# A change to a kernel

A Trainium2 kernel in raw Bass. Each change is traced through the code before it is run; then its result is given, and at the end why.

## The inputs

From the reference program:

~~~python
kernel_name = 'mk_recurrent_d1_jaxref_r8_f4af7a'
~~~

The reference program's inputs, by name, type and shape:

~~~text
L0_attn_x: float32 [4, 256, 512]
L0_attn_wq: float32 [512, 4096]
L0_attn_wk: float32 [512, 1024]
L0_attn_wv: float32 [512, 1024]
L0_attn_wo: float32 [4096, 512]
L0_ffn_w1: int32 [5504, 64]
L0_ffn_s1: float32 [11008]
L0_ffn_w2: int32 [5504, 64]
L0_ffn_s2: float32 [11008]
L0_ffn_w3: int32 [5504, 64]
L0_ffn_s3: float32 [11008]
~~~

## The kernel

This version passes the check below. Parts that the changes do not touch are left out, as marked.

~~~python
from contextlib import ExitStack
import numpy as np
import concourse.bass as bass
from concourse import mybir
B, SEQ, D = 4, 256, 512
HD, NQ, NKV = 128, 32, 8
GH = NQ // NKV
HALF = HD // 2
F = 1376
GROUP = 64
P = 128
TOK = B * SEQ
NT = TOK // P
DT = D // P
IT = 512
FT = -(-F // P)
FR = F - (FT - 1) * P
PK = D // 2
R2 = F * D // 2 // GROUP // P
# ... lines 20 to 25 left out
C_COS, C_SIN, C_MASK, C_ID, C_W = 0, SEQ, 2 * SEQ, 2 * SEQ + 3 * P, 2 * SEQ + 4 * P
def build(nc, x, wq, wk, wv, wo, w1, s1, w2, s2, w3, s3, const, out):
    f32, f32r, i32 = mybir.dt.float32, mybir.dt.float32r, mybir.dt.int32
# ... lines 29 to 34 left out
    w13_v = [w.rearrange("(h r) c -> h (r c)", r=PK // GROUP) for w in (w1, w3)]
    s13_v = [s.rearrange("(h g) -> h g", g=D // GROUP) for s in (s1, s3)]
    w2_v = w2.rearrange("(p r) c -> p (r c)", r=R2)
    s2_v = s2.rearrange("(p g) -> p g", g=2 * R2)
    ctx = ExitStack()
    with ctx:
        def sb(name, shape, dt, at=ctx):
            return at.enter_context(nc.sbuf_tensor(name, shape, dt))
        def sem(name):
            return ctx.enter_context(nc.semaphore(name))
        gate = sb("gate", [P, NT, D], f32)
        cst = sb("cst", [P, C_W], f32)
        cos, sin = cst[:, C_COS:C_COS + SEQ], cst[:, C_SIN:C_SIN + SEQ]
        mask, ident = cst[:, C_MASK:C_MASK + 3 * P], cst[:, C_ID:C_ID + P]
        raw = sb("raw", [P, RING, D], f32)
        xh = sb("xh", [P, DT, TOK], f32r)
# ... lines 51 to 57 stand in the diff
        W13h = sb("W13h", [P, 2, 2, DT, P], f32r, ffn)
        W13l = sb("W13l", [P, 2, 2, DT, P], f32r, ffn)
        NR2 = 11
        packed2 = sb("packed2", [P, 2, NR2 * GROUP], i32, ffn)
        nib2 = sb("nib2", [P, 2, NR2 * GROUP], i32, ffn)
        s2s = sb("s2s", [P, 2 * R2], f32, ffn)
        stat = sb("stat", [P, NT, 6], f32, ffn)
        mv = sb("mv", [P, NT, 2], f32, ffn)
# ... lines 66 to 80 stand in the diff
        swap = sb("swap", [P, 2, IT], f32, main)
        vT = sb("vT", [P, IT], f32, main)
        k = sb("k", [P, 2, IT], f32, main)
        q = sb("q", [P, 2, GH, IT], f32, main)
        probs = sb("probs", [P, 2 * GH, 3 * P], f32, main)
        vh = sb("vh", [P, 2, IT // P, HD], f32r, main)
        vl = sb("vl", [P, 2, IT // P, HD], f32r, main)
# ... lines 88 to 94 left out
        oh = sb("oh", [P, 4, GH, P], f32r, main)
        ol = sb("ol", [P, 4, GH, P], f32r, main)
        woh = sb("woh", [P, GH, D], f32r, main)
        wol = sb("wol", [P, GH, D], f32r, main)
        acc = sb("acc", [P, NT, D], f32, main)
        bank = [ctx.enter_context(nc.psum_tensor(f"bank{i}", [P, 512], f32)) for i in range(8)]
# ... lines 101 to 107 stand in the diff
            sem("zeroed"), sem("stats_done"), sem("mv_done"), sem("ln_small"), sem("std_done"))
# ... lines 109 to 115 stand in the diff
        scores_ps, masked, nmax_done, exp_done, rinv_done, probs_done = (
            sem("scores_ps"), sem("masked"), sem("nmax_done"), sem("exp_done"), sem("rinv_done"),
            sem("probs_done"))
        proj_ps, cos_done, swapped, sin_done, rope_done = (
            sem("proj_ps"), sem("cos_done"), sem("swapped"), sem("sin_done"), sem("rope_done"))
        vT_done, v_ps, vh_done, vl_done = sem("vT_done"), sem("v_ps"), sem("vh_done"), sem("vl_done")
        pT_ps, ph_done, pl_done = sem("pT_ps"), sem("ph_done"), sem("pl_done")
        o_ps, oh_done, ol_done = sem("o_ps"), sem("oh_done"), sem("ol_done")
        y_ps, acc_done = sem("y_ps"), sem("acc_done")
        wh_done, wl_done = sem("wh_done"), sem("wl_done")
        rest_mul, rest_done = sem("rest_mul"), sem("rest_done")
        gated, final = sem("gated"), sem("final")
        def wait(eng, s, value):
            if isinstance(value, int) and value <= 0:
                return
            eng.wait_ge(s, value)
# ... lines 132 to 135 left out
        block = ctx.enter_context(nc.Block())
        def wo_chunk(g, h):
            return CHUNKS * g + (6 + h)
        def in_chunk(g, c):
            return CHUNKS * g + c
        @block.sync
# ... lines 142 to 161 stand in the diff
                r0, r1 = NR2 * i, min(NR2 * i + NR2, R2)
# ... lines 163 to 170 stand in the diff
                src = (wk_v, wv_v)[c][:, :, bass.ds(g * HD, HD)] if c < 2 else \
                    wq_v[:, :, bass.ds(g * (GH * HD) + (c - 2) * HD, HD)]
                s = w if isinstance(w, int) else c + CHUNKS
                sp.dma_start(raw[:, s % RING, :].rearrange("p (t n) -> p t n", t=DT), src) \
                    .then_inc(raw_in[s % RING], 16)
            for c in range(6):
                wait(sp, wl_done, c - RING + 1)
                load_in(c, 0, c)
            def group_loads(g, last):
                for h in range(GH):
                    wait(sp, wl_done, wo_chunk(g, h) - RING + 1)
                    sp.dma_start(raw[:, (6 + h) % RING, :], wo[bass.ds(g * (GH * HD) + h * HD, HD), :]) \
                        .then_inc(raw_in[(6 + h) % RING], 16)
                if not last:
                    for c in range(6):
                        wait(sp, wl_done, in_chunk(g + 1, c) - RING + 1)
                        load_in(None, g + 1, c)
            group_loads(0, False)
            with sp.Fori(1, NKV - 1) as g:
                group_loads(g, False)
            group_loads(NKV - 1, True)
            for t in range(NT + RING):
                if t < NT:
                    if t < RING:
                        sp.wait_ge(wl_done, ALL_W + t - RING + 1)
                    else:
                        sp.wait_ge(rest_done, t - RING + 1)
                    sp.dma_start(raw[:, (ALL_W + t) % RING, :], x_v[:, t, :]).then_inc(raw_in[(ALL_W + t) % RING], 16)
                if t >= RING:
                    sp.wait_ge(final, t - RING + 1)
                    sp.dma_start(out_v[:, t - RING, :], gate[:, t - RING, :]).then_inc(out_done, 16)
# ... lines 202 to 219 stand in the diff
            def flat(ap):
                return ap.rearrange("p t n -> p (t n)")
            def lo_in(g, c):
                w_lo(in_chunk(g, c), c % RING, flat(wih[:, c]), flat(wil[:, c]))
            def lo_wo(g, h):
                w_lo(wo_chunk(g, h), (6 + h) % RING, woh[:, h, :], wol[:, h, :])
            def sin_part(g, bp, c):
# ... lines 227 to 229 left out
                nc.gpsimd.tensor_tensor(v, v, spread(sin.unsqueeze(1), P, 2, SEQ), ALU.mult).then_inc(sin_done, 1)
            pool.wait_ge(ab_ps, 4 * FT)
# ... lines 232 to 235 left out
            def rest(t):
                pool.wait_ge(acc_done, 8 * (NKV - 2) + t + 1)
                pool.wait_ge(gate_done, NT)
                nc.gpsimd.tensor_tensor(acc[:, t, :], acc[:, t, :], gate[:, t, :], ALU.mult).then_inc(rest_mul, 1)
# ... lines 240 to 244 left out
            def step(g, bp, last):
# ... lines 246 to 249 left out
                if not more:
                    for t in range(4, NT):
# ... lines 252 to 271 left out
                step(g, 1, last)
            group(0)
            with pool.Fori(1, NKV - 1) as g:
                group(g)
            group(NKV - 1, True)
        @block.scalar
# ... lines 278 to 325 stand in the diff
            def hi_in(g, c):
                wait(act, proj_ps, cnt(6, g, -1, c + 1))
                w_hi(c % RING, 2 * g + (c // RING + 1), wih[:, c].rearrange("p t n -> p (t n)"))
            def hi_wo(g, h):
                wait(act, y_ps, 8 * g)
                w_hi((6 + h) % RING, 2 * g + ((6 + h) // RING + 1), woh[:, h, :])
            def halves(g, bp, c):
                a = 5 * bp + c
                act.wait_ge(proj_ps, cnt(6, g, bp, (c + 2 if c else 1)))
                wait(act, rope_done, cnt(5, g, bp, c - 1))
                src = PJ_B[(c + 1 if c else 0) % 2]
                nc.scalar.activation(swap[0:HALF, a % 2, :], src[HALF:P, :], ACT.Copy)
                nc.scalar.activation(swap[HALF:P, a % 2, :], src[0:HALF, :], ACT.Copy).then_inc(swapped, 1)
            def v_out(g, bp):
                act.wait_ge(proj_ps, cnt(6, g, bp, 2))
                wait(act, v_ps, cnt(1, g, bp, 0))
                nc.scalar.activation(vT[:, :], PJ_B[1][:, :], ACT.Copy).then_inc(vT_done, 1)
            def v_hi(g, bp, t_bank):
                act.wait_ge(v_ps, cnt(1, g, bp, 1))
                wait(act, o_ps, cnt(4, g, bp, -4))
                nc.scalar.activation(vh[:, bp].rearrange("p t n -> p (t n)"), t_bank[:, :],
                                     ACT.Copy).then_inc(vh_done, 1)
# ... lines 348 to 354 left out
            def p_hi(g, bp, b, r):
                j = 4 * b + r
                act.wait_ge(pT_ps, cnt(6, g, bp, 3 * b + r + 1))
                wait(act, o_ps, cnt(4, g, bp, 2 * b))
                nc.scalar.activation(ph[:, r, :], T_B[(7 * bp + j) % 2][:, :], ACT.Copy).then_inc(ph_done, 1)
            def o_hi(g, bp, j):
                act.wait_ge(o_ps, cnt(4, g, bp, j + 1))
                wait(act, y_ps, cnt(4, g, bp, j - 3))
                nc.scalar.activation(oh[:, j].rearrange("p h n -> p (h n)"), O_B[j % 2][:, :],
# ... lines 364 to 370 stand in the diff
                hi_in(0, c)
            halves(0, 0, 0)
            v_out(0, 0)
            gates(range(4))
            halves(0, 0, 1)
            v_hi(0, 0, T_B[1])
            gates(range(4, NT))
# ... lines 378 to 441 left out
            def group(g, last=False):
                step(g, 0, last)
                step(g, 1, last)
            group(0)
            with act.Fori(1, NKV - 1) as g:
                group(g)
# ... lines 448 to 457 stand in the diff
            for i in range(NT):
                dve.wait_ge(stats_done, i + 1)
                nc.vector.bn_aggr(mv[:, i, :], stat[:, i, :]).then_inc(mv_done, 1)
            dve.wait_ge(mv_done, NT)
            nc.vector.tensor_scalar(std[:, 0, :], mv[:, :, 1], EPS, None, ALU.add).then_inc(ln_small, 1)
# ... lines 463 to 465 left out
            nc.vector.tensor_tensor(std[:, 3, :], std[:, 2, :], std[:, 2, :], ALU.mult).then_inc(ln_small, 1)
            dve.wait_ge(ln_small, 3)
            nc.vector.tensor_tensor(std[:, 1, :], std[:, 3, :], std[:, 0, :], ALU.mult).then_inc(ln_small, 1)
            dve.wait_ge(ln_small, 4)
            nc.vector.tensor_scalar(std[:, 3, :], std[:, 1, :], -0.5, 1.5, ALU.mult, ALU.add).then_inc(ln_small, 1)
# ... lines 471 to 488 stand in the diff
                dve.wait_ge(nib_done, t + 1)
# ... lines 490 to 496 stand in the diff
                                               in1=spread(sc[:, 1].unsqueeze(2), P, GS, GROUP),
                                               op0=ALU.add, op1=ALU.mult).then_inc(W13_done, 1)
            def w13_lo(t, s2_):
                for m in range(2):
                    dve.wait_ge(W13h_done, 2 * t + (m + 1))
# ... lines 502 to 513 stand in the diff
                dve.wait_ge(w2_in[i % 2], 16 * (i // 2 + 1))
                wait(dve, W2_done, i)
                src = packed2[:, i % 2, 0:n * GROUP]
                nc.vector.tensor_scalar(nib2[:, 0, 0:n * GROUP], src, 4, None, ALU.arith_shift_right)
                nc.vector.tensor_scalar(nib2[:, 1, 0:n * GROUP], src, 15, 8, ALU.bitwise_and,
                                        ALU.bitwise_xor).then_inc(nib2_done, 1)
                dve.wait_ge(nib2_done, i + 1)
                nb = [nib2[:, a, 0:n * GROUP].rearrange("p (r c) -> p r c", c=GROUP) for a in range(2)]
                sc = s2s[:, 2 * r0:2 * r1].rearrange("p (r n) -> p n r", n=2)
                nc.vector.tensor_tensor(W2n[:, r0:r1, 0, :], nb[0], spread(sc[:, 0].unsqueeze(2), P, n, GROUP),
                                        ALU.mult)
# ... lines 525 to 579 stand in the diff
                dst = q[:, bp, c - 1, :] if c else k[:, bp, :]
                nc.vector.tensor_tensor(dst.rearrange("p (b n) -> p b n", b=2),
                                        PJ_B[(c + 1 if c else 0) % 2][:, :].rearrange("p (b n) -> p b n", b=2),
                                        spread(cos.unsqueeze(1), P, 2, SEQ), ALU.mult).then_inc(cos_done, 1)
            def rotate(g, bp, c):
# ... lines 585 to 588 left out
            def negate(g, bp, b, h):
                s = 4 * b + h
                dve.wait_ge(masked, cnt(8, g, bp, s + 1))
                nc.vector.tensor_scalar(nmx[:, s, :], mx[:, s, :], -SM, None, ALU.mult).then_inc(nmax_done, 1)
            def masking(g, bp, b, h0):
                wait(dve, pT_ps, cnt(6, g, bp, 3 * b - 3))
                for h in (h0, h0 + 1):
                    s = 4 * b + h
                    dve.wait_ge(scores_ps, cnt(8, g, bp, s + 1))
                    if h > h0:
                        negate(g, bp, b, h0)
                    else:
                        nc.vector.memset(pace[:, s // 2:s // 2 + 1], 0.0)
                    for i, (c0, c1) in enumerate(((0, P), (P, 3 * P))):
                        m = nc.vector.tensor_tensor_reduce(
                            out=probs[:, s, c0:c1], in0=S_B[s % 2][:, c0:c1], in1=mask[:, c0:c1], scale=1.0,
                            scalar=NEG, op0=ALU.add, op1=ALU.max, accum_out=mx[:, s, i:i + 1])
                    m.then_inc(masked, 1)
                negate(g, bp, b, h0 + 1)
            def normalise(g, bp, b, h):
# ... lines 609 to 612 left out
                for i, (c0, c1) in enumerate(((0, P), (P, 3 * P))):
                    m = nc.vector.tensor_scalar(probs[:, s, c0:c1], probs[:, s, c0:c1], rinv[:, s, i:i + 1], None,
                                                ALU.mult)
                m.then_inc(probs_done, 1)
            def p_lo(g, bp, b, r):
                dve.wait_ge(ph_done, cnt(6, g, bp, 3 * b + r + 1))
                nc.vector.tensor_tensor(pl[:, r, :], T_B[(7 * bp + 4 * b + r) % 2][:, :], ph[:, r, :].bitcast(f32),
                                        ALU.subtract).then_inc(pl_done, 1)
            def v_lo(g, bp, t_bank):
                dve.wait_ge(vh_done, cnt(1, g, bp, 1))
                nc.vector.tensor_tensor(vl[:, bp].rearrange("p t n -> p (t n)"), t_bank[:, :],
                                        vh[:, bp].rearrange("p t n -> p (t n)").bitcast(f32),
                                        ALU.subtract).then_inc(vl_done, 1)
            def o_lo(g, bp, j):
                dve.wait_ge(oh_done, cnt(4, g, bp, j + 1))
                nc.vector.tensor_tensor(ol[:, j].rearrange("p h n -> p (h n)"), O_B[j % 2][:, :],
                                        oh[:, j].rearrange("p h n -> p (h n)").bitcast(f32),
                                        ALU.subtract).then_inc(ol_done, 1)
            def accumulate(g, bp, t):
                dve.wait_ge(y_ps, cnt(4, g, bp, t + 1))
                wait(dve, acc_done, cnt(4, g, bp, t - 7))
                a, o = acc[:, 4 * bp + t, :], O_B[t % 2][:, :]
                if isinstance(g, int) and g == 0:
# ... lines 636 to 638 left out
            def finish(bp, t):
# ... lines 640 to 642 left out
                o = gate[:, n, :]
                nc.vector.tensor_tensor(o, O_B[t % 2][:, :], o, ALU.mult).then_inc(acc_done, 1)
                dve.wait_ge(acc_done, 8 * (NKV - 1) + n + 1)
                nc.vector.tensor_tensor(o, o, acc[:, n, :], ALU.add).then_inc(final, 1)
            dve.wait_ge(hl_done, 2 * FT)
            cos_part(0, 0, 0)
            ffn_add(FT // 2)
# ... lines 650 to 656 left out
            dve.wait_ge(const_in, 16)
            masking(0, 0, 0, 0)
            masking(0, 0, 0, 2)
            for h in range(GH):
                normalise(0, 0, 0, h)
            def step(g, bp, last):
# ... lines 663 to 689 left out
                masking(g, bp, 1, 0)
                normalise(g, bp, 1, 0)
                normalise(g, bp, 1, 1)
                masking(g, bp, 1, 2)
# ... lines 694 to 709 left out
                    cos_part(ng, nbp, 4)
                o_lo(g, bp, 2)
                o_lo(g, bp, 3)
                masking(ng, nbp, 0, 0)
                rotate(ng, nbp, 4)
# ... lines 715 to 724 stand in the diff
                    finish(0, 2)
                    for h in range(GH):
                        normalise(ng, nbp, 1, h)
                    return
                accumulate(g, bp, 0)
                masking(ng, nbp, 0, 2)
# ... lines 731 to 741 left out
            with dve.Fori(1, NKV - 1) as g:
# ... lines 743 to 745 left out
        def _(pe):
            def three(out_, pairs, midway=None):
                n = len(pairs)
                for i, (sh, sl, mh, ml) in enumerate(pairs):
                    if midway and i == n // 2:
                        midway()
                    nc.tensor.matmul(out_, sh, mh, start=(i == 0), stop=False)
                    nc.tensor.matmul(out_, sh, ml, start=False, stop=False)
# ... lines 754 to 765 stand in the diff
                    wait(pe, W13l_done, 2 * t + (m - 1))
                    for d in range(DT):
# ... lines 768 to 785 stand in the diff
                                            W2f[:, j * F + t * P:j * F + t * P + rows], ident)
                i.then_inc(W2_ps, 1)
            def w2_mult(u, pair):
# ... lines 789 to 820 stand in the diff
                if c == 3:
                    wait(pe, vT_done, cnt(1, g, bp, 1))
                else:
                    r = {0: -1, 1: 0, 2: 1, 4: 2, 5: 3}[c]
                    wait(pe, cos_done, cnt(5, g, bp, r))
                cols = slice(bp * IT, bp * IT + IT)
                three(PJ_B[c % 2][:, :],
                      [(wih[:, c, d, :], wil[:, c, d, :], xh[:, d, cols], xl[:, d, cols])
                       for d in range(DT)], midway).then_inc(proj_ps, 1)
            def v_turn(g, bp, t_bank):
                pe.wait_ge(vT_done, cnt(1, g, bp, 1))
                for t in range(IT // P):
                    i = nc.tensor.transpose(t_bank[:, t * P:(t + 1) * P], vT[:, t * P:(t + 1) * P], ident)
                i.then_inc(v_ps, 1)
            def scores(g, bp, b, h):
# ... lines 836 to 838 left out
                wait(pe, masked, cnt(8, g, bp, s - 1))
# ... lines 840 to 843 left out
            def p_turn(g, bp, b, r, last):
# ... lines 845 to 852 left out
                else:
                    wait(pe, pl_done, cnt(6, g, bp, {0: -1, 1: 0, 2: 1, 4: 3, 6: 4}[j]))
                    if j == 1:
                        pe.wait_ge(vl_done, cnt(1, g, bp, 1))
                for h in range(GH):
                    i = nc.tensor.transpose(T_B[(7 * bp + j) % 2][:, h * P:(h + 1) * P],
                                            probs[:, 4 * b + h, r * P:(r + 1) * P], ident)
                i.then_inc(pT_ps, 1)
            def attend(g, bp, b, late=False):
                pe.wait_ge(vl_done, cnt(1, g, bp, 1))
                for t in range(2):
                    j = 2 * b + t
                    if b == 0:
                        wait(pe, acc_done, cnt(4, g, bp, t - 1))
# ... lines 867 to 872 left out
                    three(O_B[j % 2][:, :], [(vh[:, bp, 2 * b + kt, :], vl[:, bp, 2 * b + kt, :],
                                              ph[:, r, :], pl[:, r, :]) for r, kt in blocks]).then_inc(o_ps, 1)
            def out_project(g, bp, t, early=False):
                pe.wait_ge(ol_done, cnt(4, g, bp, t + 1 if t > 1 or early else t + 3))
                if t > 1:
                    pe.wait_ge(acc_done, cnt(4, g, bp, t - 1))
                if bp == 0 and t == 0:
                    pe.wait_ge(wl_done, wo_chunk(g, GH - 1) + 1)
                three(O_B[t % 2][:, :], [(oh[:, t, h, :], ol[:, t, h, :], woh[:, h, :], wol[:, h, :])
                                         for h in range(GH)]).then_inc(y_ps, 1)
# ... lines 883 to 889 stand in the diff
                project(0, 0, c)
            for h in range(GH):
                scores(0, 0, 0, h)
            def step(g, bp, last):
                ng, nbp = (g, 1) if bp == 0 else (g + 1, 0)
                more = not (last and bp == 1)
                if not more:
                    p_turn(g, bp, 0, 0, True)
                    p_turn(g, bp, 0, 1, True)
                    out_project(g, 0, 3)
# ... lines 900 to 903 left out
                    out_project(g, bp, 0, True)
                    p_turn(g, bp, 1, 2, True)
                    out_project(g, bp, 1, True)
                    attend(g, bp, 1, True)
                    out_project(g, bp, 2)
                    out_project(g, bp, 3)
# ... lines 910 to 932 left out
                    project(ng, nbp, 5, lambda: p_turn(g, bp, 1, 2, False))
                attend(g, bp, 1)
                if more:
                    scores(ng, nbp, 0, 0)
                    scores(ng, nbp, 0, 1)
# ... lines 938 to 951 stand in the diff
                step(g, 0, last)
                step(g, 1, last)
            group(0)
            with pe.Fori(1, NKV - 1) as g:
                group(g)
# ... lines 957 to 971 left out
def kernel(**inputs):
# ... lines 973 to 982 left out
    args.append(nc.dram_tensor("out_0", (B, SEQ, D), _mybir.dt.float32, kind="ExternalOutput").ap())
# ... lines 984 to 986 left out
~~~

## The check

Each version is built for the chip and then run in the instruction-level simulator with its race detector on. The run must end, and the outputs must be finite and agree with the reference within bounds. A version can fail by a data race, a semaphore race, a deadlock, NaN or inf, wrong values, a read of memory that it has not written, or a refusal by the build. The simulator fills memory that was never written with NaN and refuses most reads of bytes that still belong to an earlier tile. The race detector takes semaphore waits and drains, with what follows from them, as order. Queue order serves between TensorE's matmuls and transposes, except in the row-tile case below; on another engine it does not order a compute instruction's write after an earlier compute instruction's read, whatever the distance. It also counts as data races, when nothing orders them, two engines on one PSUM bank and 32-partition quadrant, reads included; two matmuls from different row tiles of one tiling mode into one bank and quadrant; and two Pool instructions in which different Q7 cores both read or both write the same 16 partitions, the cores being counted from each operand's start partition. A wait on an engine's compute instruction covers its earlier compute instructions. Most reads of SBUF or PSUM bytes last written under another tensor's name are refused, padding included.

## Change 1, to the kernel above

~~~diff
--- before.py
+++ after.py
@@ -51,7 +51,7 @@
         xl = sb("xl", [P, DT, TOK], f32r)
         main = ctx.enter_context(ExitStack())
         ffn = ctx.enter_context(ExitStack())
-        packed = sb("packed", [P, 4, 2, PK], i32, ffn)
+        packed = sb("packed", [P, 2, 2, PK], i32, ffn)
         s13 = sb("s13", [P, FT, 2, D // GROUP], f32, ffn)
         nib = sb("nib", [P, 2, 2 * PK], i32, ffn)
         W13 = sb("W13", [P, 2, 2, D], f32, ffn)
@@ -66,15 +66,15 @@
         std = sb("std", [P, 4, NT], f32, ffn)
         act_h = sb("act_h", [P, 2, IT], f32, ffn)
         early = ffn.enter_context(ExitStack())
+        W2n = sb("W2n", [P, R2, 2, GROUP], f32, early)
         xn = sb("xn", [P, NT, D], f32, early)
-        W2n = sb("W2n", [P, R2, 2, GROUP], f32, early)
         early.close()
-        hid_hl = sb("hid_hl", [P, 2, 2, 2, TOK], f32r, ffn)
-        gap = sb("gap", [P, R2 * 2 * GROUP + NT * D - 8 * TOK], f32, ffn)
+        sb("over_W2n", [P, R2, 2, GROUP], f32, ffn)
+        hh = sb("hh", [P, 2, TOK], f32r, ffn)
+        hl = sb("hl", [P, 2, TOK], f32r, ffn)
+        W2raw = sb("W2raw", [P, 2, D], f32, ffn)
         W2h = sb("W2h", [P, FT, D], f32r, ffn)
         W2l = sb("W2l", [P, FT, D], f32r, ffn)
-        hh = [hid_hl[:, s // 2, 0, s % 2, :] for s in range(4)]
-        hl = [hid_hl[:, s // 2, 1, s % 2, :] for s in range(4)]
         ffn.close()
         wih = sb("wih", [P, 6, DT, P], f32r, main)
         wil = sb("wil", [P, 6, DT, P], f32r, main)
@@ -101,7 +101,7 @@
         S_B, PJ_B, T_B, O_B = bank[0:2], bank[2:4], bank[4:6], bank[6:8]
         const_in, s13_in, s2_in, out_done = sem("const_in"), sem("s13_in"), sem("s2_in"), sem("out_done")
         x_in = [sem(f"x_in{i}") for i in range(4)]
-        w13_in = [sem(f"w13_in{i}") for i in range(4)]
+        w13_in = [sem(f"w13_in{i}") for i in range(2)]
         w2_in = [sem(f"w2_in{i}") for i in range(2)]
         raw_in = [sem(f"raw_in{i}") for i in range(RING)]
         zeroed, stats_done, mv_done, ln_small, std_done = (
@@ -109,7 +109,8 @@
         xn_done, xT_ps, xh_done, xl_done = sem("xn_done"), sem("xT_ps"), sem("xh_done"), sem("xl_done")
         nib_done, W13_done, W13_ps, W13h_done, W13l_done = (
             sem("nib_done"), sem("W13_done"), sem("W13_ps"), sem("W13h_done"), sem("W13l_done"))
-        nib2_done, W2_done, W2_ps, W2h_done = sem("nib2_done"), sem("W2_done"), sem("W2_ps"), sem("W2h_done")
+        nib2_done, W2_done, W2_ps, W2h_done, W2l_done = (
+            sem("nib2_done"), sem("W2_done"), sem("W2_ps"), sem("W2h_done"), sem("W2l_done"))
         ab_ps, silu_done, h_done, hh_done, hl_done = (
             sem("ab_ps"), sem("silu_done"), sem("h_done"), sem("hh_done"), sem("hl_done"))
         ffn_ps, ffn_read, gate_done = sem("ffn_ps"), sem("ffn_read"), sem("gate_done")
@@ -142,20 +143,19 @@
         def _(sp):
             for i in range(4):
                 sp.dma_start(xn[:, 2 * i:2 * i + 2, :], x_v[:, 2 * i:2 * i + 2, :]).then_inc(x_in[i], 16)
-                if i == 0:
-                    sp.dma_start(cst[:, :], const).then_inc(const_in, 16)
+            sp.dma_start(cst[:, :], const).then_inc(const_in, 16)
             def load13(t):
                 rows = P if t < FT - 1 else FR
-                wait(sp, nib_done, t - 3)
+                wait(sp, nib_done, t - 1)
                 for m in range(2):
-                    sp.dma_start(packed[0:rows, t % 4, m, :], w13_v[m][t * P:t * P + rows, :]) \
-                        .then_inc(w13_in[t % 4], 16)
-            sp.wait_ge(zeroed, 2)
+                    sp.dma_start(packed[0:rows, t % 2, m, :], w13_v[m][t * P:t * P + rows, :]) \
+                        .then_inc(w13_in[t % 2], 16)
+            load13(0)
+            sp.wait_ge(zeroed, 1)
             for m in range(2):
                 sp.dma_start(s13[:, 0:FT - 1, m, :],
                              s13_v[m][0:(FT - 1) * P, :].rearrange("(t p) g -> p t g", p=P)).then_inc(s13_in, 16)
                 sp.dma_start(s13[0:FR, FT - 1, m, :], s13_v[m][(FT - 1) * P:F, :]).then_inc(s13_in, 16)
-            load13(0)
             load13(1)
             sp.dma_start(s2s[:, :], s2_v).then_inc(s2_in, 16)
             for i in range(4):
@@ -163,8 +163,9 @@
                 wait(sp, nib2_done, i - 1)
                 sp.dma_start(packed2[:, i % 2, 0:(r1 - r0) * GROUP],
                              w2_v[:, r0 * GROUP:r1 * GROUP]).then_inc(w2_in[i % 2], 16)
-                if i < 2:
-                    load13(2 + i)
+                if i == 1:
+                    load13(2)
+                    load13(3)
             for t in range(4, FT):
                 load13(t)
             def load_in(w, g, c):
@@ -202,18 +203,30 @@
             sp.wait_ge(out_done, 16 * NT)
         @block.gpsimd
         def _(pool):
-            def hid_lo(t, s4):
+            nc.gpsimd.memset(s13[:, FT - 1, :, :], 0.0).then_inc(zeroed, 1)
+            pool.wait_ge(zeroed, 1)
+            nc.gpsimd.memset(W2h[FR:P, FT - 1, :].bitcast(f32), 0.0).then_inc(zeroed, 1)
+            pool.wait_ge(zeroed, 2)
+            nc.gpsimd.memset(W2l[FR:P, FT - 1, :].bitcast(f32), 0.0).then_inc(zeroed, 1)
+            def hid_lo(t, s):
                 for half in range(2):
                     pool.wait_ge(hh_done, 2 * t + (half + 1))
                     cols = slice(half * IT, half * IT + IT)
-                    nc.gpsimd.tensor_tensor(hl[s4][:, cols], act_h[:, half, :], hh[s4][:, cols].bitcast(f32),
+                    nc.gpsimd.tensor_tensor(hl[:, s, cols], act_h[:, half, :], hh[:, s, cols].bitcast(f32),
                                             ALU.subtract).then_inc(hl_done, 1)
-            for t in range(2):
-                hid_lo(t, t)
-            with pool.Fori(0, 2) as v:
-                for j in range(4):
-                    hid_lo(4 * v + (2 + j), (2 + j) % 4)
-            hid_lo(FT - 1, (FT - 1) % 4)
+            hid_lo(0, 0)
+            hid_lo(1, 1)
+            for t in range(FT):
+                rows = P if t < FT - 1 else FR
+                pool.wait_ge(W2h_done, t + 1)
+                nc.gpsimd.tensor_tensor(W2l[0:rows, t, :], W2raw[0:rows, t % 2, :],
+                                        W2h[0:rows, t, :].bitcast(f32), ALU.subtract).then_inc(W2l_done, 1)
+            hid_lo(2, 0)
+            with pool.Fori(0, 3) as v:
+                hid_lo(2 * v + 3, 1)
+                hid_lo(2 * v + 4, 0)
+            hid_lo(9, 1)
+            hid_lo(10, 0)
             def w_lo(w, slot, hi, lo):
                 pool.wait_ge(wh_done, w + 1)
                 nc.gpsimd.tensor_tensor(lo, raw[:, slot, :], hi.bitcast(f32), ALU.subtract).then_inc(wl_done, 1)
@@ -278,48 +291,68 @@
         def _(act):
             act.wait_ge(ln_small, 1)
             nc.scalar.activation(std[:, 1, :], std[:, 0, :], ACT.Sqrt).then_inc(std_done, 1)
-            for i in range(NT):
-                act.wait_ge(xT_ps, i + 1)
-                nc.scalar.activation(xh[:, :, i * P:(i + 1) * P],
-                                     bank[i % 4][:, :].rearrange("p (t n) -> p t n", t=DT),
-                                     ACT.Copy).then_inc(xh_done, 1)
-            def w13_hi(t, s2_):
+            def x_hi(tiles):
+                for i in tiles:
+                    act.wait_ge(xT_ps, i + 1)
+                    nc.scalar.activation(xh[:, :, i * P:(i + 1) * P],
+                                         bank[i][:, :].rearrange("p (t n) -> p t n", t=DT),
+                                         ACT.Copy).then_inc(xh_done, 1)
+            def w13_hi(t, s):
                 for m in range(2):
                     act.wait_ge(W13_ps, 2 * t + (m + 1))
                     wait(act, ab_ps, 4 * t - 4)
-                    nc.scalar.activation(W13h[:, s2_, m].rearrange("p t n -> p (t n)"), bank[m][:, :],
+                    nc.scalar.activation(W13h[:, s, m].rearrange("p t n -> p (t n)"), bank[m][:, :],
                                          ACT.Copy).then_inc(W13h_done, 1)
-            def hidden(t, u, s4):
-                for half in range(2):
-                    act.wait_ge(ab_ps, 4 * t + (2 * half + 1))
-                    wait(act, hl_done, 2 * t + (half - 1))
-                    nc.scalar.activation(act_h[:, half, :], bank[2 + 2 * half][:, :], ACT.Silu) \
-                        .then_inc(silu_done, 1)
-                for half in range(2):
-                    act.wait_ge(h_done, 2 * t + (half + 1))
-                    if not isinstance(u, int) or u:
-                        act.wait_ge(ffn_read, 8 * u + (FT - 8))
-                    nc.scalar.activation(hh[s4][:, half * IT:half * IT + IT], act_h[:, half, :],
-                                         ACT.Copy).then_inc(hh_done, 1)
-            def w2_hi(t):
-                act.wait_ge(W2_ps, t + 1)
-                nc.scalar.activation(W2h[:, t, :].rearrange("h (p j) -> h j p", j=4)[0:(P if t < FT - 1 else FR)],
-                                     bank[6 + t % 2][0:(P if t < FT - 1 else FR), :]
-                                     .rearrange("h (j p) -> h j p", j=4), ACT.Copy).then_inc(W2h_done, 1)
+            def silu(t, half):
+                act.wait_ge(ab_ps, 4 * t + (2 * half + 1))
+                wait(act, hl_done, 2 * t + (half - 1))
+                nc.scalar.activation(act_h[:, half, :], bank[2 + 2 * half][:, :], ACT.Silu).then_inc(silu_done, 1)
+            def hid_hi(t, u, half):
+                act.wait_ge(h_done, 2 * t + (half + 1))
+                wait(act, ffn_read, 8 * u)
+                nc.scalar.activation(hh[:, t % 2 if isinstance(t, int) else odd[0], half * IT:half * IT + IT],
+                                     act_h[:, half, :], ACT.Copy).then_inc(hh_done, 1)
+            odd = [0]
+            def hidden(t, u, s, turn_next=True):
+                odd[0] = s
+                silu(t, 0)
+                hid_hi(t, u, 0)
+                silu(t, 1)
+                if turn_next:
+                    w13_hi(t + 1, 1 - s)
+                hid_hi(t, u, 1)
+            def w2_split(tiles):
+                for t in tiles:
+                    rows = P if t < FT - 1 else FR
+                    act.wait_ge(W2_ps, t + 1)
+                    wait(act, W2l_done, t - 1)
+                    src = bank[6 + t % 2][0:rows, :].rearrange("h (j p) -> h j p", j=4)
+                    nc.scalar.activation(W2raw[0:rows, t % 2, :].rearrange("h (p j) -> h j p", j=4), src, ACT.Copy)
+                    nc.scalar.activation(W2h[0:rows, t, :].rearrange("h (p j) -> h j p", j=4), src,
+                                         ACT.Copy).then_inc(W2h_done, 1)
+            act.wait_ge(zeroed, 3)
+            x_hi(range(4))
             w13_hi(0, 0)
+            silu(0, 0)
+            x_hi(range(4, NT))
+            hid_hi(0, 0, 0)
+            silu(0, 1)
             w13_hi(1, 1)
-            hidden(0, 0, 0)
-            for t in range(6):
-                w2_hi(t)
-            w13_hi(2, 0)
+            hid_hi(0, 0, 1)
             hidden(1, 0, 1)
-            for t in range(6, FT):
-                w2_hi(t)
-            with act.Fori(0, 2) as v:
-                for j in range(4):
-                    w13_hi(4 * v + (3 + j), (3 + j) % 2)
-                    hidden(4 * v + (2 + j), 2 * v + (1 + j // 2), (2 + j) % 4)
-            hidden(FT - 1, FT // 2, (FT - 1) % 4)
+            silu(2, 0)
+            w2_split(range(4))
+            silu(2, 1)
+            w2_split(range(4, 6))
+            w13_hi(3, 1)
+            w2_split(range(6, FT))
+            hid_hi(2, 1, 0)
+            hid_hi(2, 1, 1)
+            with act.Fori(0, 3) as v:
+                hidden(2 * v + 3, v + 1, 1)
+                hidden(2 * v + 4, v + 2, 0)
+            hidden(9, 4, 1)
+            hidden(10, 5, 0, False)
             def w_hi(slot, use, hi):
                 act.wait_ge(raw_in[slot], 16 * use)
                 nc.scalar.activation(hi, raw[:, slot, :], ACT.Copy).then_inc(wh_done, 1)
@@ -364,7 +397,7 @@
                                      ACT.Copy).then_inc(oh_done, 1)
             def gates(tiles):
                 for t in tiles:
-                    act.wait_ge(ffn_read, FT + 5 * NT + t + 1)
+                    act.wait_ge(ffn_read, 5 * NT + t + 1)
                     nc.scalar.activation(gate[:, t, :], gate[:, t, :], ACT.Silu).then_inc(gate_done, 1)
             act.wait_ge(ab_ps, 4 * FT)
             for c in range(6):
@@ -448,10 +481,6 @@
             group(NKV - 1, True)
         @block.vector
         def _(dve):
-            nc.vector.memset(s13[:, FT - 1, :, :], 0.0).then_inc(zeroed, 1)
-            nc.vector.memset(packed[:, (FT - 1) % 4, :, :], 0).then_inc(zeroed, 1)
-            nc.vector.memset(W2h[FR:P, FT - 1, :].bitcast(f32), 0.0).then_inc(zeroed, 1)
-            nc.vector.memset(W2l[FR:P, FT - 1, :].bitcast(f32), 0.0).then_inc(zeroed, 1)
             for i in range(NT):
                 dve.wait_ge(x_in[i // 2], 16)
                 nc.vector.bn_stats(stat[:, i, :], xn[:, i, :]).then_inc(stats_done, 1)
@@ -471,18 +500,18 @@
             dve.wait_ge(ln_small, 5)
             nc.vector.tensor_tensor(std[:, 1, :], std[:, 3, :], std[:, 2, :], ALU.mult).then_inc(ln_small, 1)
             dve.wait_ge(ln_small, 6)
-            for i in range(NT):
+            def norm(i):
                 nc.vector.tensor_scalar(xn[:, i, :], xn[:, i, :], mv[:, i, 0:1], std[:, 1, i:i + 1],
                                         ALU.subtract, ALU.mult).then_inc(xn_done, 1)
             def x_lo(i):
                 dve.wait_ge(xh_done, i + 1)
                 cols = slice(i * P, (i + 1) * P)
-                nc.vector.tensor_tensor(xl[:, :, cols], bank[i % 4][:, :].rearrange("p (t n) -> p t n", t=DT),
+                nc.vector.tensor_tensor(xl[:, :, cols], bank[i][:, :].rearrange("p (t n) -> p t n", t=DT),
                                         xh[:, :, cols].bitcast(f32), ALU.subtract).then_inc(xl_done, 1)
-            def dequant13(t, s4, use):
-                dve.wait_ge(w13_in[s4], 32 * use)
+            def dequant13(t, s, use):
+                dve.wait_ge(w13_in[s], 32 * use)
                 wait(dve, W13_done, t)
-                src = packed[:, s4].rearrange("p m c -> p (m c)")
+                src = packed[:, s].rearrange("p m c -> p (m c)")
                 nc.vector.tensor_scalar(nib[:, 0, :], src, 4, None, ALU.arith_shift_right)
                 nc.vector.tensor_scalar(nib[:, 1, :], src, 15, 8, ALU.bitwise_and, ALU.bitwise_xor) \
                     .then_inc(nib_done, 1)
@@ -490,7 +519,7 @@
                 wait(dve, W13_ps, 2 * t - 2)
                 n = [nib[:, i, :].rearrange("p (g c) -> p g c", c=GROUP) for i in range(2)]
                 sc = s13[:, bass.ds(t, 1), :, :].rearrange("p o m (g n) -> p n (o m g)", n=2)
-                o = W13[:, s4 % 2].rearrange("p m (g n c) -> p n (m g) c", n=2, c=GROUP)
+                o = W13[:, s].rearrange("p m (g n c) -> p n (m g) c", n=2, c=GROUP)
                 GS = 2 * DT
                 nc.vector.tensor_tensor(o[:, 0], n[0], spread(sc[:, 0].unsqueeze(2), P, GS, GROUP), ALU.mult)
                 nc.vector.scalar_tensor_tensor(out=o[:, 1], in0=n[1], scalar=-8.0,
@@ -502,12 +531,11 @@
                     nc.vector.tensor_tensor(W13l[:, s2_, m].rearrange("p t n -> p (t n)"), bank[m][:, :],
                                             W13h[:, s2_, m].rearrange("p t n -> p (t n)").bitcast(f32),
                                             ALU.subtract).then_inc(W13l_done, 1)
-            def hid(t):
-                for half in range(2):
-                    dve.wait_ge(silu_done, 2 * t + (half + 1))
-                    dve.wait_ge(ab_ps, 4 * t + (2 * half + 2))
-                    nc.vector.tensor_tensor(act_h[:, half, :], act_h[:, half, :], bank[3 + 2 * half][:, :],
-                                            ALU.mult).then_inc(h_done, 1)
+            def hid(t, half):
+                dve.wait_ge(silu_done, 2 * t + (half + 1))
+                dve.wait_ge(ab_ps, 4 * t + (2 * half + 2))
+                nc.vector.tensor_tensor(act_h[:, half, :], act_h[:, half, :], bank[3 + 2 * half][:, :],
+                                        ALU.mult).then_inc(h_done, 1)
             def dequant2(i):
                 r0, r1 = NR2 * i, min(NR2 * i + NR2, R2)
                 n = r1 - r0
@@ -525,55 +553,62 @@
                 nc.vector.scalar_tensor_tensor(out=W2n[:, r0:r1, 1, :], in0=nb[1], scalar=-8.0,
                                                in1=spread(sc[:, 1].unsqueeze(2), P, n, GROUP),
                                                op0=ALU.add, op1=ALU.mult).then_inc(W2_done, 1)
-            def w2_lo(t):
-                rows = P if t < FT - 1 else FR
-                dve.wait_ge(W2h_done, t + 1)
-                perm = "h (p j) -> h j p"
-                nc.vector.tensor_tensor(W2l[:, t, :].rearrange(perm, j=4)[0:rows],
-                                        bank[6 + t % 2][0:rows, :].rearrange("h (j p) -> h j p", j=4),
-                                        W2h[:, t, :].bitcast(f32).rearrange(perm, j=4)[0:rows],
-                                        ALU.subtract).then_inc(ffn_read, 1)
             def ffn_add(u):
                 for i in range(NT):
                     dve.wait_ge(ffn_ps, 8 * u + (i + 1))
-                    if u:
-                        dve.wait_ge(ffn_read, 8 * u + (FT + i - 7))
-                    src = bank[6 + (FT + i) % 2][:, :]
-                    if u:
+                    src = bank[6 + i % 2][:, :]
+                    if isinstance(u, int) and u == 0:
+                        nc.vector.tensor_copy(gate[:, i, :], src).then_inc(ffn_read, 1)
+                    else:
+                        dve.wait_ge(ffn_read, 8 * u + (i - 7))
                         nc.vector.tensor_tensor(gate[:, i, :], gate[:, i, :], src, ALU.add).then_inc(ffn_read, 1)
-                    else:
-                        nc.vector.tensor_copy(gate[:, i, :], src).then_inc(ffn_read, 1)
+            dve.wait_ge(zeroed, 1)
+            for i in range(4):
+                norm(i)
             dve.wait_ge(s13_in, 64)
-            dve.wait_ge(zeroed, 4)
             dequant13(0, 0, 1)
             for i in range(4):
                 x_lo(i)
-            dequant13(1, 1, 1)
+            w13_lo(0, 0)
+            for i in range(4, NT):
+                norm(i)
             for i in range(4, NT):
                 x_lo(i)
-            w13_lo(0, 0)
+            dequant13(1, 1, 1)
+            hid(0, 0)
             w13_lo(1, 1)
+            hid(0, 1)
             dve.wait_ge(s2_in, 16)
-            for i in range(4):
-                dequant2(i)
-            hid(0)
-            dequant13(2, 2, 1)
-            for t in range(6):
-                w2_lo(t)
+            dequant2(0)
+            dequant13(2, 0, 2)
+            dequant2(1)
+            hid(1, 0)
             w13_lo(2, 0)
-            hid(1)
-            dequant13(3, 3, 1)
-            for t in range(6, FT):
-                w2_lo(t)
-            for t in range(2, FT - 1):
-                w13_lo(t + 1, (t + 1) % 2)
-                if t + 2 < FT:
-                    dequant13(t + 2, (t + 2) % 4, (t + 2) // 4 + 1)
-                hid(t)
-                if t % 2:
-                    ffn_add(t // 2 - 1)
-            hid(FT - 1)
-            ffn_add(FT // 2 - 1)
+            dequant2(2)
+            hid(1, 1)
+            dequant2(3)
+            dequant13(3, 1, 2)
+            hid(2, 0)
+            w13_lo(3, 1)
+            hid(2, 1)
+            dequant13(4, 0, 3)
+            ffn_add(0)
+            with dve.Fori(0, 3) as v:
+                hid(2 * v + 3, 0)
+                w13_lo(2 * v + 4, 0)
+                hid(2 * v + 3, 1)
+                dequant13(2 * v + 5, 1, v + 3)
+                hid(2 * v + 4, 0)
+                ffn_add(v + 1)
+                w13_lo(2 * v + 5, 1)
+                hid(2 * v + 4, 1)
+                dequant13(2 * v + 6, 0, v + 4)
+            hid(9, 0)
+            w13_lo(10, 0)
+            hid(9, 1)
+            hid(10, 0)
+            ffn_add(4)
+            hid(10, 1)
             def cos_part(g, bp, c):
                 dve.wait_ge(swapped, cnt(5, g, bp, c + 1))
                 wait(dve, scores_ps, cnt(8, g, bp, -8))
@@ -715,10 +750,10 @@
                 if last:
                     finish(0, 0)
                     masking(ng, nbp, 0, 2)
+                    masking(ng, nbp, 1, 0)
                     normalise(ng, nbp, 0, 0)
                     normalise(ng, nbp, 0, 1)
                     finish(0, 1)
-                    masking(ng, nbp, 1, 0)
                     normalise(ng, nbp, 0, 2)
                     normalise(ng, nbp, 0, 3)
                     masking(ng, nbp, 1, 2)
@@ -754,12 +789,12 @@
                     m = nc.tensor.matmul(out_, sl, mh, start=False, stop=(i == n - 1))
                 return m
             pe.wait_ge(const_in, 16)
-            for i in range(NT):
-                pe.wait_ge(xn_done, i + 1)
-                wait(pe, xl_done, i - 3)
-                for d in range(DT):
-                    m = nc.tensor.transpose(bank[i % 4][:, d * P:(d + 1) * P], xn[:, i, d * P:(d + 1) * P], ident)
-                m.then_inc(xT_ps, 1)
+            def x_turn(tiles):
+                for i in tiles:
+                    pe.wait_ge(xn_done, i + 1)
+                    for d in range(DT):
+                        m = nc.tensor.transpose(bank[i][:, d * P:(d + 1) * P], xn[:, i, d * P:(d + 1) * P], ident)
+                    m.then_inc(xT_ps, 1)
             def w13_turn(t, s2_):
                 pe.wait_ge(W13_done, t + 1)
                 for m in range(2):
@@ -768,18 +803,24 @@
                         i = nc.tensor.transpose(bank[m][:, d * P:(d + 1) * P],
                                                 W13[:, s2_, m, d * P:(d + 1) * P], ident)
                     i.then_inc(W13_ps, 1)
-            def w13_mult(t, s2_):
+            def w13_mult(t, s, between=None):
+                between = between or {}
                 for half in range(2):
                     wait(pe, h_done, 2 * t + (half - 1))
+                    if isinstance(t, int) and t == 0:
+                        pe.wait_ge(xl_done, 4 * (half + 1))
                     cols = slice(half * IT, half * IT + IT)
                     for m in range(2):
                         pe.wait_ge(W13l_done, 2 * t + (m + 1))
                         three(bank[2 + 2 * half + m][:, :],
-                              [(W13h[:, s2_, m, d, :], W13l[:, s2_, m, d, :], xh[:, d, cols], xl[:, d, cols])
+                              [(W13h[:, s, m, d, :], W13l[:, s, m, d, :], xh[:, d, cols], xl[:, d, cols])
                                for d in range(DT)]).then_inc(ab_ps, 1)
+                        for act_ in between.get(2 * half + m, ()):
+                            act_()
             def w2_turn(t):
                 rows = P if t < FT - 1 else FR
-                wait(pe, ffn_read, t - 1)
+                pe.wait_ge(W2_done, 4)
+                wait(pe, W2h_done, t - 1)
                 W2f = W2n[:, :, :, :].rearrange("p r n c -> p (r n c)")
                 for j in range(4):
                     i = nc.tensor.transpose(bank[6 + t % 2][0:rows, j * P:(j + 1) * P],
@@ -789,32 +830,34 @@
                 for i in range(NT):
                     if i == 0:
                         pe.wait_ge(hl_done, 4 * u + 2 * len(pair))
-                    wait(pe, ffn_read, 8 * u + (FT + i - 1))
+                    if isinstance(u, int) and u == 0 and i < 2:
+                        pe.wait_ge(W2h_done, FT)
+                        pe.wait_ge(W2l_done, FT)
+                    else:
+                        pe.wait_ge(ffn_read, 8 * u + (i - 1))
                     cols = slice(i * P, (i + 1) * P)
-                    three(bank[6 + (FT + i) % 2][:, :],
-                          [(hh[s][:, cols], hl[s][:, cols],
+                    three(bank[6 + i % 2][:, :],
+                          [(hh[:, s, cols], hl[:, s, cols],
                             W2h[:, bass.ds(2 * u + e, 1), :].rearrange("p o d -> p (o d)"),
                             W2l[:, bass.ds(2 * u + e, 1), :].rearrange("p o d -> p (o d)"))
                            for e, s in enumerate(pair)]).then_inc(ffn_ps, 1)
-            pe.wait_ge(xl_done, NT)
+            def turns2(*tiles):
+                return [lambda t=t: w2_turn(t) for t in tiles]
+            x_turn(range(4))
+            pe.wait_ge(xl_done, 2)
             w13_turn(0, 0)
-            w13_turn(1, 1)
-            w13_mult(0, 0)
-            pe.wait_ge(W2_done, 4)
-            for t in range(6):
+            w13_mult(0, 0, {1: [lambda: x_turn(range(4, NT))], 2: [lambda: w13_turn(1, 1)]})
+            w13_mult(1, 1, {2: [lambda: w13_turn(2, 0)]})
+            w13_mult(2, 0, {0: turns2(0, 1), 1: turns2(2, 3), 2: turns2(4, 5) + [lambda: w13_turn(3, 1)],
+                            3: turns2(6, 7)})
+            for t in range(8, FT):
                 w2_turn(t)
-            w13_turn(2, 0)
-            w13_mult(1, 1)
-            for t in range(6, FT):
-                w2_turn(t)
-            with pe.Fori(0, 2) as v:
-                for j in range(4):
-                    w13_turn(4 * v + (3 + j), (3 + j) % 2)
-                    w13_mult(4 * v + (2 + j), (2 + j) % 2)
-                    if j % 2:
-                        w2_mult(2 * v + j // 2, (0, 1) if j == 1 else (2, 3))
-            w13_mult(FT - 1, (FT - 1) % 2)
-            w2_mult(FT // 2 - 1, (0, 1))
+            w2_mult(0, (0, 1))
+            with pe.Fori(0, 3) as v:
+                w13_mult(2 * v + 3, 1, {2: [lambda: w13_turn(2 * v + 4, 0)]})
+                w13_mult(2 * v + 4, 0, {1: [lambda: w2_mult(v + 1, (0, 1))], 2: [lambda: w13_turn(2 * v + 5, 1)]})
+            w13_mult(9, 1, {2: [lambda: w13_turn(10, 0)]})
+            w13_mult(10, 0, {1: [lambda: w2_mult(4, (0, 1))]})
             def project(g, bp, c, midway=None):
                 if bp == 0:
                     pe.wait_ge(wl_done, in_chunk(g, c) + 1)
@@ -883,7 +926,7 @@
             pe.wait_ge(h_done, 2 * FT)
             project(0, 0, 0)
             project(0, 0, 1)
-            w2_mult(FT // 2, (2,))
+            w2_mult(FT // 2, (0,))
             project(0, 0, 2)
             v_turn(0, 0, T_B[1])
             for c in range(3, 6):
@@ -938,14 +981,15 @@
                 out_project(g, bp, 0)
                 scores(ng, nbp, 0, 2)
                 scores(ng, nbp, 0, 3)
-                out_project(g, bp, 1)
                 if last:
                     scores(ng, nbp, 1, 0)
                     scores(ng, nbp, 1, 1)
+                    out_project(g, bp, 1)
                     out_project(g, bp, 2)
                     scores(ng, nbp, 1, 2)
                     scores(ng, nbp, 1, 3)
                     return
+                out_project(g, bp, 1)
                 out_project(g, bp, 2)
                 out_project(g, bp, 3)
             def group(g, last=False):
~~~

### Trace

1. Hunks, in order.
- `packed` goes from 4 slots to 2.
- `W2n` now precedes `xn`. `over_W2n`, `hh`, `hl` and `W2raw` replace `hid_hl` and `gap`.
- `w13_in` has 2 semaphores; `W2l_done` is new.
- SP: the `cst` load moves, `load13` uses `t % 2`, `load13(0)` comes earlier, and tiles 2 and 3 load at `i == 1`.
- Pool: takes three memsets, splits hid through `hl[:, s]`, and subtracts for `W2l`.
- Act: `x_hi` on `bank[i]`, `silu`/`hid_hi`/`hidden`, `w2_split`, `Fori(0, 3)`; the `gates` constant drops FT.
- DVE: memsets gone, `norm(i)`, new order, `w2_lo` gone, a loop.
- Last step: one `masking` moves earlier and `out_project(g, bp, 1)` moves later.
- PE: `x_turn`, `between` callbacks, `w2_turn` waits on `W2h_done`, `w2_mult` on bank `6 + i % 2`, slots (0, 1), final pair `(0,)`.

2. Space, in words per partition. `packed` falls 2048 to 1024. Formerly `W2n`+`xn` were 5504+4096 = 9600, refilled by 8192+1408. Now `over_W2n` 5504, `hh` 2048 and `hl` 2048 make 9600, and `W2raw` adds 1024. The total is unchanged and `W2h` keeps its offset.

3. Do `hh`/`hl` overwrite live `xn`? They cover exactly the 4096 words of `xn`. The first write, `hid_hi(0, 0, 0)`, follows `x_hi(range(4, NT))` on Act, which waited `xT_ps` 8, so every transpose of `xn` has finished. Pool's `hl` write waits `hh_done`. `W2n` and `W2raw` lie over nothing earlier.

4. Main tensors over the shifted ffn tensors. `act_h` sits at about 11366-12390, inside `q` for bp 1; DVE waits `hl_done` 2*FT before `cos_part`. `wih`/`wil` cover packed through `W13h`, and both writers wait `ab_ps` 44. `vl` touches the first words of `hh`; `v_lo` needs `vh_done`, hence `v_turn`, which PE issues after `w2_mult(FT // 2, (0,))`. `probs` and `vh` overlap `W2n`, whose last PE read is older still. `oh` may meet `W2raw`; it is written after `o_ps`, and PE had waited `W2l_done` FT.

5. Removed memset of `packed`. Tile 10 loads 96 rows into slot 0. Rows 96-127 hold tile 8's integers, written under the same name. The s13 rows there are zero: Pool memsets them, SP waits `zeroed` 1 before its s13 DMA, and DVE waits both. Product zero, so no NaN arises.

6. Pool's memsets start at partition 0, then 96, then 96. Cores 6-7 and then 0-1 write partitions 96-127, a possible clash. `pool.wait_ge(zeroed, 1)` and `(zeroed, 2)` separate the three. The next Pool write, `hid_lo(0, 0)`, uses cores 6-7 there again; it waits `hh_done`, and Act had waited `zeroed` 3. Closed. `W2l` memset reaches PE through `W2l_done` 11.

7. Packed slots. Tile t waits `nib_done` t-1, so tile t-2 is consumed and its 32 counted. Uses: t=2→2, t=4→3, v=0 gives t=5 use 3 and t=6 use 4, v=2 gives t=9 use 5 and t=10 use 6. Each equals t//2+1. SP at `i == 1` needs `nib_done` 2, which `dequant13(1, 1, 1)` gives before `dequant2(0)`. Loads 2 and 3 of packed2 need `nib2_done` 1 and 2, both produced from earlier loads.

8. X phase. Banks 0-3 are turned; `xl_done` 2 frees banks 0 and 1 for `w13_turn(0, 0)`; `xl_done` 4 frees 2 and 3. After ab 2, tiles 4-7 go to banks 4-7; half 1 waits `xl_done` 8. Does DVE reach `x_lo(4..7)`? It first does `w13_lo(0, 0)`, whose inputs PE and Act give before `x_turn(4..)`. No cycle. Then `hid(0, 0)` needs silu 1 and ab 2, already there.

9. Tiles 1-2. `w13_turn(2, 0)` needs W13_done 3; DVE runs `dequant13(2, 0, 2)` before `hid(1, 0)`. `w13_lo(2, 0)` needs `w13_hi(2, 0)`, which needs ab 7 and W13_ps 6; PE passes both with `h_done` 2. `w2_turn(0)` needs W2_done 4, after `hid(1, 1)` with ab 8, which exists. `w2_turn(2)` needs W2h_done 1; Act reaches `w2_split(0)` after ab 9. Turns 4 and 5 need W2h 3 and 4, in `w2_split(range(4))`. Turns 6 and 7 need 5 and 6, reached after ab 11. `w13_hi(3, 1)` needs turn 3, placed before turn 6. Pool enters its W2l loop after hh_done 4, already given. All progress.

10. `W2raw` slots: Act waits W2l_done t-1, so t-2 has been read. Both Act writes precede `W2h_done`, whose wait covers the earlier one. Pool reads SBUF only, with rows and column permutation equal on both operands. PSUM banks 6/7: `w2_turn` waits `W2h_done` t-1, the only reader left. `w2_mult(0)` for i<2 waits W2h_done 11.

11. hh reuse. `hid_hi(t, u)` waits ffn_read 8u: t=2,3 u=1; t=4 u=2; t=8 u=4; t=10 u=5, wait 40. Each is t//2, so the slot's last pair is read. Inside the loop `odd[0]` is 1 then 0. For `act_h`, `hl_done` 2t+half-1 covers Pool and, through `hh_done`, Act's own read.

12. Loop trip v=0. `w13_mult(3)` waits h_done 5 and 6; `w13_turn(4, 0)` needs dequant 4, issued before `ffn_add(0)`. In `w13_mult(4)`, `w2_mult(1)` comes after ab 18; Act stops at `hid_hi(4, 2, 0)` for ffn_read 16, DVE does `hid(4, 0)` then `ffn_add(1)`, and PE needs hl_done 8. Middle trip v=1: tiles 5 and 6, pair 2, `hl_done` 12. Last trip v=2: tiles 7 and 8, pair 3, `hl_done` 16. Tail: `w2_mult(4)` needs hl_done 20; `ffn_add(4)` precedes `hid(10, 1)`, so ffn_read 40 releases `silu(10, 1)`.

13. W13h slot: `w13_hi` waits ab 4t-4, the end of tile t-2. Banks 0/1: turn waits W13l_done 2t+m-1. Banks 2-5: h_done 2t+half-1. Accumulation waits 8u+i-7 match the prior write of `gate`. PE's 8u+i-1 matches the prior read of the bank two tiles back.

14. Hand-over. `gates` waits 5*NT+t+1, since ffn_read no longer gets FT increments. Bank parity swapped for the last pair; `attend` waits `vl_done`, a DVE increment after `ffn_add(FT // 2)`. Any other ffn_read use would be in omitted lines, which stay unseen.

15. Last step. PE scores s=4 and 5 need masked counts 3 and 4, given by `masking(ng, nbp, 0, 2)` before. DVE's moved masking waits for exactly these, and PE now issues them before `out_project(g, bp, 1)`; `finish(0, 1)` comes later. `out_project(2)` needs `finish(0, 0)`, earlier on DVE. Scores 6 and 7 need masked 5 and 6. The probs overwrite is guarded by `pT_ps`. Some lines of `scores` are left out.

16. Weighing. Every new reuse distance agrees with its wait, and no cycle appears. The riskiest access is the write of `hh` over `xn` and over the previous pair, closed by `act.wait_ge(xT_ps, i + 1)` for i=7 and by `wait(act, ffn_read, 8 * u)`. The forecast is a pass, with the residue in omitted lines.

Verdict before the run: it passes the check (chance of passing: 86 in 100).

### Result

The version passed the check.

## Why change 1 passed

A near version failed with a data race:

~~~text
RaceCondition: Serialization hazard (Pool instruction with Q7 core 6 writing SBUF partitions 96-111 then Pool instruction with Q7 core 0 writing SBUF partitions 96-111): the earlier instruction is Pool instruction #5 and engine Pool is only synchronized with Pool instructions through #4 when the current instruction issues; two Q7 cores both reading, or both writing, the same 16 SBUF partitions at the same time can corrupt data and hang the Pool engine (seen on trn2 hardware). Make the Pool engine wait for the earlier instruction's completion before it issues the current one.
Earlier instruction:
[cut]
~~~

From that version to this one:

~~~diff
--- before.py
+++ after.py
@@ -205,5 +205,7 @@
         def _(pool):
             nc.gpsimd.memset(s13[:, FT - 1, :, :], 0.0).then_inc(zeroed, 1)
+            pool.wait_ge(zeroed, 1)
             nc.gpsimd.memset(W2h[FR:P, FT - 1, :].bitcast(f32), 0.0).then_inc(zeroed, 1)
+            pool.wait_ge(zeroed, 2)
             nc.gpsimd.memset(W2l[FR:P, FT - 1, :].bitcast(f32), 0.0).then_inc(zeroed, 1)
             def hid_lo(t, s):
~~~

The easiest place to break is Pool's new opening trio of memsets. The first, on `s13[:, FT - 1, :, :]`, starts at partition 0, so core 6 writes partitions 96-111. The second, on `W2h[FR:P, FT - 1, :]`, starts at `FR` = 1376 - 10*128 = 96. Cores are counted from the operand's start partition, so core 0 writes 96-111 there.

The near version issued these with no wait between them. Its message names exactly core 6 then core 0 on "SBUF partitions 96-111", with Pool synchronized only through #4 while the earlier instruction is #5. The operand names are cut, so the pair is likely `s13` then `W2h`. `pool.wait_ge(zeroed, 1)` closes it.

The deciding rule is in the check's text and the message. The Trainium skill's GPSIMD page adds that consecutive Pool instructions are no barrier between cores.

`W2h` and `W2l` both start at 96 and give the same cores the same partitions, so this rule does not need `pool.wait_ge(zeroed, 2)`. A version with only the first wait was not run. The next full-height Pool write, in `hid_lo(0, 0)`, waits for `hh_done`, and Act reaches that increment only after `act.wait_ge(zeroed, 3)`.

On a chip. No chip run of this version is shown, and a pass in the simulator leaves that open.

The trace in hindsight. The forecast was right. Step 6 decided it: it found start partitions 0, 96 and 96, named cores 6-7 against 0-1 on partitions 96-127, and closed the clash with the waits and, for `hid_lo(0, 0)`, with `hh_done` behind `zeroed` 3. Step 16 ranked the reuse of `xn` by `hh` as riskiest, while the near run shows the memset pair was the fragile place. Step 4's "`oh` may meet `W2raw`", step 14's `ffn_read` uses and step 15's `scores` rested partly on left-out lines; the pass settles these only for the simulator.

To carry over. When memsets move to Pool, count the Q7 cores from each operand's start partition, and where two consecutive ones give the same 16 partitions to different cores, look for a wait on the earlier one's completion.
